# A change to a kernel

A Trainium2 kernel in raw Bass. Each change is traced through the code before it is run; then its result is given, and at the end why.

## The inputs

From the reference program:

~~~python
kernel_name = 'mk_gnn_ffn_d2_gnn_r8_8cd1f0'
~~~

The reference program's inputs, by name, type and shape:

~~~text
x: float32 [6250, 256]
src: int32 [206250]
dst: int32 [206250]
L0_gnn_W: float32 [256, 256]
L0_gnn_a_left: float32 [8, 32]
L0_gnn_a_right: float32 [8, 32]
L0_ffn_W_gat: float32 [256, 16]
L0_ffn_att_src: float32 [4, 4]
L0_ffn_att_dst: float32 [4, 4]
L0_ffn_b_gat: float32 [16]
L0_ffn_ln_gamma: float32 [16]
L0_ffn_ln_beta: float32 [16]
L0_ffn_W1: float32 [4, 256, 512]
L0_ffn_b1: float32 [4, 512]
L0_ffn_W2: float32 [4, 512, 256]
L0_ffn_b2: float32 [4, 256]
L0_ffn_edge_index: int32 [2, 131072]
L1_gnn_weight: float32 [4, 256, 64]
L1_gnn_att_src: float32 [1, 4, 64]
L1_gnn_att_dst: float32 [1, 4, 64]
L1_gnn_bias: float32 [256]
L1_ffn_router_w: float32 [8, 256]
L1_ffn_w1: float32 [8, 682, 256]
L1_ffn_w2: float32 [8, 256, 682]
L1_ffn_w3: float32 [8, 682, 256]
~~~

## The kernel

This version passes the check below. Parts that the changes do not touch are left out, as marked.

~~~python
from contextlib import ExitStack
import concourse.bass as bass
from concourse import mybir
ALU = mybir.AluOpType
ACT = mybir.ActivationFunctionType
AX = mybir.AxisListType
F32 = mybir.dt.float32
I32 = mybir.dt.int32
ds = bass.ds
P = 128
N = 6250
D = 256
NT = 49
NR = NT * P
NTP = 50
NP = NTP * P
DUMMY = NP
# ... lines 18 to 33 left out
COARSE = 512
class Cfg:
    def __init__(self, name, E, F, RS):
# ... lines 37 to 39 left out
        self.rows = self.total // ROW + 2
# ... lines 41 to 53 left out
    def sb(self, name, shape, dt=F32):
        return self.st.enter_context(self.nc.sbuf_tensor(f"{self.tag}_{name}", shape, dt))
# ... lines 56 to 62 left out
class Count:
    def __init__(self, sem, base=0):
        self.sem, self.base, self.n = sem, base, 0
# ... lines 66 to 69 left out
    def wait(self, eng):
        eng.wait_ge(self.sem, self.base + self.n)
    def link(self, eng, ins):
        self.inc(ins)
        self.wait(eng)
# ... lines 75 to 86 left out
class Sorter:
# ... lines 88 to 107 left out
    def part(self, lo, hi):
        turns = 0
        for i, (s, (n, cur)) in enumerate(zip(self.steps, self.at)):
            if lo <= i < hi:
                yield s, n, cur, turns
            turns += s[0] in ("turn", "back")
    def vector(self, dve, lo=0, hi=1 << 30):
        for s, n, cur, nturn in self.part(lo, hi):
# ... lines 116 to 147 left out
    def tensor(self, pe, lo=0, hi=1 << 30):
        for s, n, cur, nturn in self.part(lo, hi):
# ... lines 150 to 165 left out
    def scalar(self, act, lo=0, hi=1 << 30):
        for s, n, cur, nturn in self.part(lo, hi):
# ... lines 168 to 177 left out
class ListSort:
# ... lines 179 to 181 left out
    def allocate(self, s, S, turned=None):
# ... lines 183 to 187 left out
        self.ids_ready, self.stored, self.ids_stored = s.sem("ids_ready"), s.sem("stored"), s.sem("ids_stored")
# ... lines 189 to 191 left out
    def load(self, eng):
        F, E = self.cfg.F, self.cfg.E
        full, rest = E // F, E % F
        eng.wait_ge(self.cleared, 3)
        for t, src in ((self.ki, self.key), (self.vi, self.payload)):
            eng.dma_start(t[0:full, :], src[0:full * F].rearrange("(p f) -> p f", f=F)).then_inc(self.in_place, 16)
            if rest:
                eng.dma_start(t[full:full + 1, 0:rest], src[full * F:E].rearrange("(p f) -> p f", p=1)).then_inc(self.in_place, 16)
        eng.dma_start(self.copies[:, self.cfg.total:self.cfg.rows * ROW], self.zeros[:, :]).then_inc(self.stored, 16)
    def store(self, nc, eng):
        F = self.cfg.F
        eng.wait_ge(self.stored, 16)
        eng.wait_ge(self.cmp_done, self.so.total)
        eng.dma_start(self.words.rearrange("(p f) -> p f", f=F), self.result[:, :]).then_inc(self.stored, 16)
        with nc.allow_non_contiguous_dma(reason="one word in 512"):
            eng.dma_start(self.firsts.rearrange("(p f) -> p f", p=P),
                          self.result[:, :].rearrange("p (f c) -> p f c", c=COARSE)[:, :, 0]).then_inc(self.stored, 16)
        eng.wait_ge(self.ids_ready, 1)
        for c in range(COPIES):
            at = ROW - c * SKIP
            eng.dma_start(self.copies[c, at:at + self.cfg.total].rearrange("(p f) -> p f", f=F), self.ids).then_inc(self.ids_stored, 16)
    def wait_words(self, eng):
        eng.wait_ge(self.stored, 16 * 3)
    def wait_stored(self, eng):
        eng.wait_ge(self.stored, 16 * 3)
        eng.wait_ge(self.ids_stored, 16 * COPIES)
# ... lines 218 to 255 left out
def rank_nodes(nc, ls, starts, inv, info, ell, S, after=None, done=0, storing=False, beside=None, zero=None):
# ... lines 257 to 264 left out
    with Scope(nc, f"rank{cfg.name}", S["keep"]) as s:
# ... lines 266 to 325 left out
        with nc.Block() as block:
            @block.sync
            def _(sp):
# ... lines 329 to 337 left out
                with nc.allow_non_contiguous_dma(reason="node order"):
                    sp.dma_start(starts[0:NP].rearrange("(t p) -> p t", p=P), start[:, 0:NTP]).then_inc(st_stored, 16)
                sp.dma_start(starts[NP:NP + 1].rearrange("(a b) -> a b", a=1), zero1[:, :]).then_inc(st_stored, 16)
                sp.wait_ge(made, 3)
                with nc.allow_non_contiguous_dma(reason="node order"):
                    sp.dma_start(inv[NR:NP].rearrange("(t p) -> p t", p=P), rank_i[:, NT:NTP]).then_inc(st_stored, 16)
# ... lines 344 to 353 left out
                with sp.Fori(0, left) as i:
# ... lines 355 to 358 left out
                    with nc.allow_non_contiguous_dma(reason="one slot of each list"):
# ... lines 360 to 376 left out
            def _(pool):
# ... lines 378 to 386 left out
                rows = words.rearrange("(r c) -> r c", c=COARSE)
# ... lines 388 to 390 left out
                for i in range(2 * NSEARCH):
                    if i >= 2:
                        pool.wait_ge(counted, (i - 1) * HALF)
                    for v in range(HALF):
                        t = i * HALF + v
                        pool.indirect_dma_start(out=row[i % 2][:, v * COARSE:(v + 1) * COARSE], out_offset=None, in_=rows,
# ... lines 397 to 442 left out
            def _(dve):
# ... lines 444 to 482 left out
                pk.link(dve, dve.tensor_scalar(real[:, :], vrow[:, :], float(N), None, ALU.is_lt))
# ... lines 484 to 541 left out
                def index(g):
# ... lines 543 to 552 left out
                    ix.link(dve, dve.tensor_scalar(cf[:, a:b], ci[:, a:b], float(cfg.rows), None, ALU.mult))
# ... lines 554 to 590 left out
                with dve.Fori(0, left) as i:
# ... lines 592 to 600 left out
                    with dve.Fori(0, n) as w:
# ... lines 602 to 607 left out
                        ws.link(dve, dve.tensor_scalar(wcf[:, :], wc[:, :], float(cfg.rows), None, ALU.mult))
# ... lines 609 to 706 left out
class Stream:
# ... lines 708 to 716 left out
    def rings(self, eng):
        return eng.value_load(self.inf[0:1, I_RINGS:I_RINGS + 1], min_val=1, max_val=self.cfg.max_slots // self.cfg.RS - 2)
    def tile(self, eng, t):
        most = self.cfg.max_slots
        ng = eng.value_load(self.inf[0:1, ds(t + I_NG, 1)], min_val=UNIT, max_val=CH)
        nk = eng.value_load(self.inf[0:1, ds(t + I_NK, 1)], min_val=1, max_val=most)
        c0 = eng.value_load(self.inf[0:1, ds(t + I_C0, 1)], min_val=0, max_val=most)
        k0 = eng.value_load(self.inf[0:1, ds(t + I_K0, 1)], min_val=0, max_val=most)
# ... lines 725 to 727 left out
    def units(self, n):
        return self.nc.s_assert_within(n, 1, CU - 1, skip_runtime_bounds_check_because="a chunk has 8 to 64 slots")
    def entries(self, u1):
        return (u1 + 2) >> 1
    def sync(self, sp):
# ... lines 733 to 738 left out
        with sp.Fori(0, rings) as r:
            for i in range(cfg.RING):
                sp.wait_ge(self.got[i], (r + 1) * (16 * SLOTS))
                sp.sem_inc(self.ready, 1)
                nxt = self.nc.s_assert_within((r + 1) * (cfg.RING * SLOTS) + i * SLOTS, 0, cfg.max_slots - SLOTS,
                                              skip_runtime_bounds_check_because="the list ends in two rings of empty slots")
# ... lines 745 to 761 left out
class Beside:
    def __init__(self, parts=()):
        self.parts = parts
        self.cuts = []
        for ls, lo, hi, first, last in parts:
            n = last - first
            self.cuts.append([lo + (hi - lo) * i // n for i in range(n + 1)])
    def allocate(self, s):
        if self.parts:
            turned = s.ps("words_turned", [P, 2048])
            for ls, lo, hi, first, last in self.parts:
                ls.so.turned = turned
    def begin_vector(self, dve):
        for ls, lo, hi, first, last in self.parts:
            if lo == 0:
                ls.clear(dve)
    def begin_scalar(self, act):
        for ls, lo, hi, first, last in self.parts:
            if lo == 0:
                ls.load(act)
    def vector(self, dve, i):
        for (ls, lo, hi, first, last), cut in zip(self.parts, self.cuts):
            if first <= i < last:
                if lo == 0 and i == first:
                    ls.pack(dve)
                ls.so.vector(dve, cut[i - first], cut[i - first + 1])
                if hi == len(ls.so.steps) and i == last - 1:
                    ls.separate(dve)
    def tensor(self, pe, i):
        for (ls, lo, hi, first, last), cut in zip(self.parts, self.cuts):
            if first <= i < last:
                ls.so.tensor(pe, cut[i - first], cut[i - first + 1])
    def scalar(self, nc, act, i):
        for (ls, lo, hi, first, last), cut in zip(self.parts, self.cuts):
            if first <= i < last:
                ls.so.scalar(act, cut[i - first], cut[i - first + 1])
                if hi == len(ls.so.steps) and i == last - 1:
                    ls.store(nc, act)
    def end_scalar(self, act):
        for ls, lo, hi, first, last in self.parts:
            if hi == len(ls.so.steps):
# ... lines 803 to 805 left out
def over(eng, first, n, body):
    if n == 1:
        body(first)
    else:
        with eng.Fori(0, n) as i:
# ... lines 811 to 1141 left out
class SmallExperts:
    EX, HID, TB = 4, 512, 2
    def __init__(self, xt, w1, b1, w2, b2, y, S):
        self.xt_d, self.w1_d, self.b1_d, self.w2_d, self.b2_d, self.y_d, self.S = xt, w1, b1, w2, b2, y, S
    def allocate(self, nc, s):
        EX, HID = self.EX, self.HID
# ... lines 1148 to 1158 left out
    def first(self, act):
        act.dma_start(self.w1[:, :].rearrange("p (e k n) -> p e k n", e=self.EX, k=2), self.w1_d.rearrange("e (k p) n -> p e k n", p=P)).then_inc(self.weights_in, 16)
        act.dma_start(self.w2[:, :].rearrange("p (e k n) -> p e k n", e=self.EX, k=4), self.w2_d.rearrange("e (k p) n -> p e k n", p=P)).then_inc(self.weights_in, 16)
        with self.nc.allow_non_contiguous_dma(reason="2048 words, one column per part of a hidden layer"):
# ... lines 1163 to 1188 left out
    def vector(self, dve, b):
        W = self.EX * D
        dve.wait_ge(self.y_made, b * 4 + 8)
        dve.wait_ge(self.y_stored, b * 16)
        for u in range(2):
            dve.tensor_tensor(self.ysb[:, u * W:(u + 1) * W], self.yp[:, u * W:(u + 1) * W], self.b2[:, :], ALU.add).then_inc(self.y_copied, 1)
# ... lines 1195 to 1240 left out
class DenseBeside:
    XB, GB = 4, 5
    def __init__(self, nc, k, H, C, x_in, x_out, table, weights, agg=None, inv=None, extra=None):
        self.nc, self.k, self.H, self.C, self.W = nc, k, H, C, H * C + 2 * H if k < 3 else EX
        self.x_in, self.x_out, self.table, self.weights, self.agg, self.inv, self.extra = x_in, x_out, table, weights, agg, inv, extra
        self.steps = ROUNDS + 2
    def allocate(self, s, S):
        k, W = self.k, self.W
# ... lines 1249 to 1251 left out
        if k < 3:
            self.rows = [s.sb(f"rows{i}", [P, U * W]) for i in range(2)]
        self.stats, self.mv, self.rstd, self.eps = s.sb("stats", [P, U * 6]), s.sb("mv", [P, U * 2]), s.sb("rstd", [P, U]), s.sb("eps", [P, 1])
        self.wcat = s.sb("wcat", [P, 2 * W])
# ... lines 1256 to 1327 left out
    def sync(self, sp, j):
# ... lines 1329 to 1347 left out
        if k < 3 and r >= 0:
            sp.wait_ge(self.rows_made, self.CHUNKS * (r + 1))
            sp.dma_start(self.table[r * U * P:(r + 1) * U * P, :].rearrange("(u p) d -> p u d", p=P), self.round3(self.rows[r % 2])).then_inc(self.t_stored[r % 2], 16)
# ... lines 1351 to 1450 left out
    def vector(self, dve, j):
# ... lines 1452 to 1455 left out
        if 0 <= r < ROUNDS:
            x3, xn3 = self.round3(self.x[r % self.XB]), self.round3(self.xn[r % 2])
# ... lines 1458 to 1463 left out
            for u in range(U):
                st.inc(dve.tensor_scalar(xn3[:, u, :], x3[:, u, :], self.mv[:, u * 2:u * 2 + 1], self.rstd[:, u:u + 1], ALU.subtract, ALU.mult))
# ... lines 1466 to 1468 left out
        if r < ROUNDS:
            x3 = self.round3(self.x[r % self.XB])
            dve.wait_ge(self.x_got[r % self.XB], (r // self.XB + 1) * 16)
            if k in (1, 3):
                dve.wait_ge(self.got[r % self.GB], (r // self.GB + 1) * (U * 16))
                st.link(dve, dve.tensor_tensor(x3, x3, self.round3(self.gat[r % self.GB]), ALU.add))
                dve.sem_inc(self.gathered_used, 1)
                if k == 3:
                    st.link(dve, dve.tensor_tensor(x3, x3, self.bias[:, :].unsqueeze(1).to_broadcast([P, U, D]), ALU.add))
                dve.sem_inc(self.summed, 1)
            if k == 2:
                dve.wait_ge(self.y_got[r % 2], (r // 2 + 1) * 16)
                for e in range(4):
                    for u in range(U):
                        st.inc(dve.scalar_tensor_tensor(out=x3[:, u, :], in0=self.y[r % 2][:, (u * 4 + e) * D:(u * 4 + e + 1) * D], scalar=self.prob[:, r * U + u, e:e + 1],
                                                        in1=x3[:, u, :], op0=ALU.mult, op1=ALU.add))
                    st.wait(dve)
                dve.sem_inc(self.summed, 1)
            for u in range(U):
                st.inc(dve.bn_stats(self.stats[:, u * 6:(u + 1) * 6], x3[:, u, :]))
# ... lines 1489 to 1493 left out
    def scalar(self, act, j):
        k, W = self.k, self.W
# ... lines 1496 to 1518 left out
        if r >= 0:
            if k < 3 and r >= 2:
                act.wait_ge(self.t_stored[r % 2], r // 2 * 16)
            w = U // self.CHUNKS * W
            for c in range(self.CHUNKS):
                n = r * self.CHUNKS + c
                act.wait_ge(self.product, n + 1)
                rows = self.rows[r % 2][:, c * w:(c + 1) * w] if k < 3 else self.logits[:, n * w:(n + 1) * w]
                act.activation(rows, self.mp[:, (n % self.MB) * 512:(n % self.MB) * 512 + w], ACT.Copy).then_inc(self.rows_made, 1)
# ... lines 1528 to 1534 left out
    def tensor(self, pe, j):
        k, W = self.k, self.W
# ... lines 1537 to 1551 left out
        if r >= 0:
# ... lines 1553 to 1555 left out
            for c in range(self.CHUNKS):
# ... lines 1557 to 1559 left out
                for u in range(c * per, (c + 1) * per):
                    at = (n % self.MB) * 512 + (u - c * per) * W
                    for kc in range(2):
                        i = (u * 2 + kc) * P
                        mm = pe.matmul(self.mp[:, at:at + W], xt[:, i:i + P], self.wc3[:, kc, :], start=(kc == 0), stop=(kc == 1))
# ... lines 1565 to 1598 left out
def prepare(nc, x, x0, tables, zeroed, S):
    with Scope(nc, "prep") as s:
# ... lines 1601 to 1603 left out
        cleared, filled, stored, step = s.sem("cleared"), s.sem("filled"), s.sem("stored"), s.sem("step")
        rest = N - (NT - 1) * P
        n = 0
        with nc.Block() as block:
# ... lines 1608 to 1617 left out
            def _(sp):
                st = Count(stored)
                st.inc(sp.dma_start(x0[0:(NT - 1) * P, :].rearrange("(a b) d -> a (b d)", a=P), x[0:(NT - 1) * P, :].rearrange("(a b) d -> a (b d)", a=P)), 16)
                st.inc(sp.dma_start(x0[(NT - 1) * P:N, :], x[(NT - 1) * P:N, :]), 16)
                sp.wait_ge(cleared, 1)
                st.inc(sp.dma_start(x0[N:N + 75, :], z[0:75, 0:D]), 16)
                st.inc(sp.dma_start(x0[N + 75:NP, :], z[0:75, 0:D]), 16)
# ... lines 1625 to 1633 left out
EX = 8
# ... lines 1635 to 1637 left out
MT = (2 * N + EX * (P - 1)) // P
SPARE = MT * P
LT = MT + 4
class EmptySlots:
# ... lines 1642 to 1646 left out
    def gpsimd(self, pool):
        pool.iota(self.dest[:, :], [[P, LT]], base=2 * NP, channel_multiplier=1).then_inc(self.made, 1)
    def vector(self, dve):
        fl = Count(self.filled)
        fl.link(dve, dve.memset(self.entry[:, :, :], NP - 1))
# ... lines 1652 to 1737 left out
def dispatch(nc, slots, w13t, w2t, R, S):
    with Scope(nc, "dispatch", S["keep"]) as s:
# ... lines 1740 to 1753 left out
        with nc.Block() as block:
# ... lines 1755 to 1781 left out
            def _(dve):
# ... lines 1783 to 1789 left out
                st.inc(dve.tensor_scalar(real[:, :], node[:, :], float(N), None, ALU.is_lt))
                st.inc(dve.tensor_scalar(fake[:, :], node[:, :], float(N), None, ALU.is_ge))
# ... lines 1792 to 1808 left out
                for c in range(2):
                    st.inc(dve.tensor_copy(entry[:, c, :, 0], node[:, :]))
                    st.inc(dve.tensor_scalar(entry[:, c, :, 1], node[:, :], float(c * NP), None, ALU.add))
# ... lines 1812 to 1827 left out
def experts(nc, xn, slots, yc, R, S):
    HC = HID // 2
    B = 3
    with Scope(nc, "experts", S["keep"]) as s:
# ... lines 1832 to 1842 left out
        with nc.Block() as block:
# ... lines 1844 to 1848 left out
            def _(pool):
                pool.wait_ge(list_in, 16)
                def scatter(t):
                    pool.wait_ge(y_copied, t + 1)
                    pool.indirect_dma_start(out=yc, in_=ysb[t % B][:, :], in_offset=None,
# ... lines 1854 to 1856 left out
                        pool.wait_ge(x_turned, t - B + 1)
                    pool.indirect_dma_start(out=x[t % B][:, :], out_offset=None, in_=xn,
                                            in_offset=bass.IndirectOffsetOnAxis(ap=lst[:, t * 4:t * 4 + 1], axis=0)).then_inc(x_in[t % B], 16)
                    if t >= B:
                        scatter(t - B)
                for t in range(MT + 1 - B, MT):
                    scatter(t)
                for b in range(B):
                    pool.wait_ge(scattered[b], MT // B * 16)
            @block.tensor
            def _(pe):
                def turn_x(t, b, n):
                    pe.wait_ge(x_in[b], n * 16)
                    pe.wait_ge(xt_made, t)
                    for kc in range(2):
                        mm = pe.transpose(xp[:, kc * P:(kc + 1) * P], x[b][:, kc * P:(kc + 1) * P], S["ident"][:, :])
                    mm.then_inc(x_turned, 1)
                def up(t, at):
                    pe.wait_ge(xt_made, t + 1)
                    for kc in range(2):
                        for c in range(4):
                            rhs = w13[:, ds(at * W13 + (kc * 2 * HID + c * HC), HC)]
                            mm = pe.matmul(hp3[:, c, 0:HC], xt[:, kc * P:(kc + 1) * P], rhs, start=(kc == 0), stop=(kc == 1))
                    mm.then_inc(hidden, 1)
                turn_x(0, 0, 1)
                first = pe.value_load(R["expert"][0:1, 0:1], min_val=0, max_val=EX - 1)
                up(0, first)
                with pe.Fori(0, MT // B) as i:
                    for b in range(B):
                        t = i * B + b
                        e = pe.value_load(R["expert"][0:1, ds(t, 1)], min_val=0, max_val=EX - 1)
                        nxt = pe.value_load(R["expert"][0:1, ds(t + 1, 1)], min_val=0, max_val=EX - 1)
                        turn_x(t + 1, (b + 1) % B, i + (2 if b == B - 1 else 1))
                        pe.wait_ge(h_made, t + 1)
                        pe.wait_ge(ht_made, t * 2)
                        for j, m in enumerate(piece):
                            mm = pe.transpose(htp[0:m, j * P:(j + 1) * P], h[:, j * P:j * P + m], S["ident"][:, :])
                        mm.then_inc(h_turned, 1)
                        up(t + 1, nxt)
                        pe.wait_ge(ht_made, t * 2 + 2)
                        pe.wait_ge(y_copied, t)
                        for j, m in enumerate(piece):
                            mm = pe.matmul(yp[:, 0:D], ht[0:m, j * P:(j + 1) * P], w2[0:m, ds(e * W2 + j * D, D)], start=(j == 0), stop=(j == HJ - 1))
                        mm.then_inc(y_made, 1)
            @block.scalar
            def _(act):
                def copy_x(t):
                    act.wait_ge(x_turned, t + 1)
                    act.wait_ge(hidden, t)
                    act.activation(xt[:, :], xp[:, 0:D], ACT.Copy).then_inc(xt_made, 1)
                def gated(t):
                    act.wait_ge(hidden, t + 1)
                    act.activation(sg[:, :].rearrange("p (c n) -> p c n", c=2), hp3[:, 0:2, 0:HC], ACT.Silu).then_inc(silu, 1)
                copy_x(0)
                gated(0)
                with act.Fori(0, MT) as t:
                    copy_x(t + 1)
                    act.wait_ge(y_made, t)
                    act.wait_ge(h_turned, t + 1)
                    act.activation(ht[:, 0:5 * P], htp[:, 0:5 * P], ACT.Copy).then_inc(ht_made, 1)
                    act.activation(ht[0:HR, 5 * P:], htp[0:HR, 5 * P:6 * P], ACT.Copy).then_inc(ht_made, 1)
                    gated(t + 1)
            @block.vector
            def _(dve):
                def multiply(t):
                    dve.wait_ge(silu, t + 1)
                    dve.wait_ge(h_turned, t)
                    dve.tensor_tensor(h[:, :].rearrange("p (c n) -> p c n", c=2), sg[:, :].rearrange("p (c n) -> p c n", c=2),
                                      hp3[:, 2:4, 0:HC], ALU.mult).then_inc(h_made, 1)
                dve.wait_ge(list_in, 16)
                def step(t, b, stores):
                    multiply(t + 1)
                    dve.wait_ge(y_made, t + 1)
                    if stores is not None:
                        dve.wait_ge(scattered[b], stores * 16)
                    dve.tensor_scalar(ysb[b][:, :], yp[:, 0:D], gate[:, ds(t * 4 + 2, 1)], None, ALU.mult).then_inc(y_copied, 1)
                multiply(0)
                for b in range(B):
                    step(b, b, None)
                with dve.Fori(0, MT // B - 1) as i:
                    for b in range(B):
                        step(i * B + (b + B), b, i + 1)
# ... lines 1939 to 1969 stand in the diff
def dram(nc, name, shape, dt=F32):
    return nc.dram_tensor(name, shape, dt, kind="Internal").ap()
def build(nc, a, out):
    lists = [
        (Cfg("0", 206250, 2048, 96), a["dst"], a["src"], None, 8, 32),
        (Cfg("1", 131072, 1024, 96), a["L0_ffn_edge_index"][1], a["L0_ffn_edge_index"][0], N - 1, 4, 4),
        (Cfg("2", 206250, 2048, 96), a["src"], a["dst"], None, 4, 64),
    ]
    x0, x1, x2, x3 = [dram(nc, f"x{i}", (NP, D)) for i in range(4)]
    xt1 = dram(nc, "xt1", (NTP, P, 2 * P))
    y1 = dram(nc, "y1", (NP, 4 * D))
    tabs, outs, invs, infos, ells, starts = [], [], [], [], [], []
    for i, (cfg, key, payload, clamp, H, C) in enumerate(lists):
        RW = H * C + 2 * H
        tabs.append(dram(nc, f"table{i}", (NP + 1, RW)))
        outs.append(dram(nc, f"agg{i}", (NP, H * C)))
        invs.append(dram(nc, f"inv{i}", (NP,), I32))
        infos.append(dram(nc, f"info{i}", (1, INFO), I32))
        ells.append(dram(nc, f"ell{i}", (P, cfg.max_slots), I32))
        starts.append(dram(nc, f"starts{i}", (NP + 1,)))
    with Scope(nc, "all") as outer:
        S = constants(nc, outer)
        prepare(nc, a["x"], x0, [(tabs[i], lists[i][4]) for i in range(3)], [o[NR:NP, :] for o in outs], S)
        sorts = [ListSort(cfg, key, payload, clamp, dram(nc, f"words{i}", (cfg.total,)), dram(nc, f"firsts{i}", (cfg.total // COARSE,)),
                          dram(nc, f"copies{i}", (COPIES, cfg.rows * ROW), I32))
                 for i, (cfg, key, payload, clamp, H, C) in enumerate(lists)]
        w13t, w2t = dram(nc, "w13t", (EX, P, 4 * HID)), dram(nc, "w2t", (EX, P, HJ * D))
        slots, yc = dram(nc, "slots", (P * LT, 4), I32), dram(nc, "yc", (2 * NP + LT * P, D))
        def rank(i, **more):
            ls = sorts[i]
            rank_nodes(nc, ls, starts[i], invs[i], infos[i], ells[i], S, **more)
        dense = [
            DenseBeside(nc, 0, 8, 32, x0, None, tabs[0],
                        {"w": a["L0_gnn_W"], "neigh": a["L0_gnn_a_left"].rearrange("(a h) c -> a (h c)", a=1), "mine": a["L0_gnn_a_right"].rearrange("(a h) c -> a (h c)", a=1)}),
            DenseBeside(nc, 1, 4, 4, x0, x1, tabs[1],
                        {"w": a["L0_ffn_W_gat"], "neigh": a["L0_ffn_att_src"].rearrange("(a h) c -> a (h c)", a=1), "mine": a["L0_ffn_att_dst"].rearrange("(a h) c -> a (h c)", a=1)},
                        agg=outs[0], inv=invs[0], extra={"xt": xt1}),
            DenseBeside(nc, 2, 4, 64, x1, x2, tabs[2],
                        {"w": a["L1_gnn_weight"], "neigh": a["L1_gnn_att_dst"].rearrange("a h c -> a (h c)"), "mine": a["L1_gnn_att_src"].rearrange("a h c -> a (h c)"),
                         "gamma": a["L0_ffn_ln_gamma"], "beta": a["L0_ffn_ln_beta"], "b_gat": a["L0_ffn_b_gat"]},
                        agg=outs[1], inv=invs[1], extra={"y": y1}),
        ]
        with Scope(nc, "first_sort", S["keep"]) as first:
            sorts[0].allocate(first, S)
            sort_first(nc, sorts[0], S)
            rank(0, storing=True, beside=dense[0], zero=EmptySlots(slots))
        with Scope(nc, "last_sort", S["keep"]) as later:
            sorts[2].allocate(later, S)
            with Scope(nc, "next_sort", S["keep"]) as soon:
                sorts[1].allocate(soon, S)
                share = Beside([(sorts[1], 0, len(sorts[1].so.steps), 0, 17), (sorts[2], 0, EARLY, 17, len(SEGS))])
                aggregate(nc, lists[0][0], 8, 32, tabs[0], infos[0], ells[0], outs[0], True, S, share, SEGS)
            rank(1, after=sorts[2], done=EARLY, beside=dense[1])
        ffn = SmallExperts(xt1, a["L0_ffn_W1"], a["L0_ffn_b1"], a["L0_ffn_W2"], a["L0_ffn_b2"], y1, S)
        aggregate_small(nc, lists[1][0], 4, 4, tabs[1], infos[1], ells[1], outs[1], S, ffn)
        rank(2, beside=dense[2])
        turns = WeightTurns(a["L1_ffn_w1"], a["L1_ffn_w2"], a["L1_ffn_w3"], w13t, w2t, S["ident"])
        aggregate(nc, lists[2][0], 4, 64, tabs[2], infos[2], ells[2], outs[2], False, S, turns, turns.segs)
        xn3 = dram(nc, "xn3", (NP, D))
        R = {"rank": outer.sb("rank", [P, NTP, EX]), "gate": outer.sb("gate", [P, NTP, EX]), "expert": outer.sb("expert", [1, MT + 1], I32)}
        dense_last(nc, DenseBeside(nc, 3, 0, 0, x2, x3, None, {"w": a["L1_ffn_router_w"], "bias": a["L1_gnn_bias"]},
                                   agg=outs[2], inv=invs[2], extra={"xn": xn3, "rank": R["rank"], "gate": R["gate"]}), S)
        with Scope(nc, "mixture", S["keep"]) as mix:
            R.update(w13=mix.sb("w13", [P, EX * W13]), w2=mix.sb("w2", [P, EX * W2]), w_in=mix.sem("w_in"))
            dispatch(nc, slots, w13t, w2t, R, S)
            experts(nc, xn3, slots, yc, R, S)
        finish(nc, x3, yc, out, S)
_ORDER = ["x", "src", "dst", "L0_gnn_W", "L0_gnn_a_left", "L0_gnn_a_right", "L0_ffn_W_gat", "L0_ffn_att_src", "L0_ffn_att_dst",
          "L0_ffn_b_gat", "L0_ffn_ln_gamma", "L0_ffn_ln_beta", "L0_ffn_W1", "L0_ffn_b1", "L0_ffn_W2", "L0_ffn_b2", "L0_ffn_edge_index",
          "L1_gnn_weight", "L1_gnn_att_src", "L1_gnn_att_dst", "L1_gnn_bias", "L1_ffn_router_w", "L1_ffn_w1", "L1_ffn_w2", "L1_ffn_w3"]
def kernel(**inputs):
    import numpy as np
    import concourse.bacc as bacc
    from concourse import mybir as mb
    from concourse.bass_utils import run_bass_kernel_spmd
    nc = bacc.Bacc("TRN2", target_bir_lowering=False, num_devices=1)
    arrays, aps = {}, {}
    for name in _ORDER:
        arr = np.ascontiguousarray(inputs[name])
        arrays[f"in_{name}"] = arr
        aps[name] = nc.dram_tensor(f"in_{name}", arr.shape, mb.dt.from_np(arr.dtype), kind="ExternalInput").ap()
    out = nc.dram_tensor("out", (N, D), mb.dt.float32, kind="ExternalOutput").ap()
# ... lines 2052 to 2054 left out
~~~

## The check

Each version is built for the chip and then run in the instruction-level simulator with its race detector on. The run must end, and the outputs must be finite and agree with the reference within bounds. A version can fail by a data race, a semaphore race, a deadlock, NaN or inf, wrong values, a read of memory that it has not written, or a refusal by the build. The simulator fills memory that was never written with NaN and refuses most reads of bytes that still belong to an earlier tile. The race detector takes semaphore waits and drains, with what follows from them, as order. Queue order serves between TensorE's matmuls and transposes, except in the row-tile case below; on another engine it does not order a compute instruction's write after an earlier compute instruction's read, whatever the distance. It also counts as data races, when nothing orders them, two engines on one PSUM bank and 32-partition quadrant, reads included; two matmuls from different row tiles of one tiling mode into one bank and quadrant; and two Pool instructions in which different Q7 cores both read or both write the same 16 partitions, the cores being counted from each operand's start partition. A wait on an engine's compute instruction covers its earlier compute instructions. Most reads of SBUF or PSUM bytes last written under another tensor's name are refused, padding included.

## Change 1, to the kernel above

~~~diff
--- before.py
+++ after.py
@@ -1939,31 +1939,35 @@
 def finish(nc, x3, yc, out, S):
     A, Q = 50, 5
     L = N // A
+    FULL = L // 16 * 16
     W = A // Q * D
     with Scope(nc, "finish", S["keep"]) as s:
         x, y0, y1 = [s.sb(n, [L, A * D]) for n in ("x", "y0", "y1")]
         came, added, done, stored = [s.sem(f"came{q}") for q in range(Q)], s.sem("added"), s.sem("done"), s.sem("stored")
         def rows(t):
             return t.rearrange("(p a) d -> p (a d)", p=L)
+        def move(eng, to, of, q, sem):
+            for lo, hi in ((0, FULL), (FULL, L)):
+                eng.dma_start(to[lo:hi, q * W:(q + 1) * W], of[lo:hi, q * W:(q + 1) * W]).then_inc(sem, 16)
         with nc.Block() as block:
             @block.scalar
             def _(act):
                 for q in range(Q):
-                    act.dma_start(y0[:, q * W:(q + 1) * W], rows(yc[0:N, :])[:, q * W:(q + 1) * W]).then_inc(came[q], 16)
-                    act.dma_start(y1[:, q * W:(q + 1) * W], rows(yc[NP:NP + N, :])[:, q * W:(q + 1) * W]).then_inc(came[q], 16)
+                    move(act, y0, rows(yc[0:N, :]), q, came[q])
+                    move(act, y1, rows(yc[NP:NP + N, :]), q, came[q])
             @block.sync
             def _(sp):
                 for q in range(Q):
-                    sp.dma_start(x[:, q * W:(q + 1) * W], rows(x3[0:N, :])[:, q * W:(q + 1) * W]).then_inc(came[q], 16)
+                    move(sp, x, rows(x3[0:N, :]), q, came[q])
                 for q in range(Q):
                     sp.wait_ge(done, q + 1)
-                    sp.dma_start(rows(out)[:, q * W:(q + 1) * W], x[:, q * W:(q + 1) * W]).then_inc(stored, 16)
-                sp.wait_ge(stored, Q * 16)
+                    move(sp, rows(out), x, q, stored)
+                sp.wait_ge(stored, Q * 32)
             @block.vector
             def _(dve):
                 for q in range(Q):
                     a, b = q * W, (q + 1) * W
-                    dve.wait_ge(came[q], 48)
+                    dve.wait_ge(came[q], 96)
                     dve.tensor_tensor(y0[:, a:b], y0[:, a:b], y1[:, a:b], ALU.add).then_inc(added, 1)
                     dve.wait_ge(added, q + 1)
                     dve.tensor_tensor(x[:, a:b], x[:, a:b], y0[:, a:b], ALU.add).then_inc(done, 1)
~~~

### Trace

1. The diff has five edits, all inside `finish`.
   - `FULL = L // 16 * 16` is a new Python integer.
   - The helper `move(eng, to, of, q, sem)` is new. It issues two DMAs per call, over rows `(0, FULL)` and `(FULL, L)`, each incrementing `sem` by 16.
   - The scalar block's loads of `y0` and `y1` go through `move`, on `came[q]`.
   - The sync block's loads of `x` and stores to `rows(out)` go through `move`, on `came[q]` and `stored`. The final wait becomes `Q * 32`.
   - The vector wait goes from 48 to 96. The two adds are as before.

2. Constants. N = 6250 and A = 50, so L = 125. `FULL` = 125 // 16 * 16 = 7 * 16 = 112. With Q = 5, W = 50 // 5 * 256 = 2560 columns. The row ranges are 0..112 (112 rows) and 112..125 (13 rows). Together they are exactly 0..125, with no gap and no overlap. Column slices for q = 0, 2, 4 are 0..2560, 5120..7680 and 10240..12800. The last ends at A * D = 12800, so nothing passes the row end.

3. Names. Could `lo`, `hi` or `FULL` shadow something used later? `lo` and `hi` are local to `move`. `L` is only read there, and `FULL` is bound before the helper is defined. The helper takes `q` and `sem` as arguments, so no late binding is involved. `x`, `y0` and `y1` keep their meaning. Each call matches the five parameters: `move(act, y0, rows(yc[0:N, :]), q, came[q])`, `move(act, y1, rows(yc[NP:NP + N, :]), q, came[q])`, `move(sp, x, rows(x3[0:N, :]), q, came[q])` and `move(sp, rows(out), x, q, stored)`.

4. Shapes and addresses. `rows` gives a [125, 12800] view of DRAM whose row step is 12800 elements, since (a d) merges contiguously. For the tail of q = 4 the source starts at 112 * 12800 + 10240 and ends, in row 124, at 124 * 12800 + 12800 = 1,600,000 = 6250 * 256. That is the exact end of the N rows of `yc[0:N]`. `yc[NP:NP + N]` is the same shape with an offset of 6400 rows and stays inside `yc`. On the SBUF side the destination is `y0[112:125, 10240:12800]`, 13 partitions by 2560, which matches. The partition dimension is dim 0 in both pieces and the last dimension is contiguous.

5. Is a DMA of 13 partitions starting at partition 112 legal, and does it give a full 16? The operands are SBUF and DRAM, float32 on both sides with no cast, issued from the scalar and sync queues, which are HWDGE. The Trainium skill's DMA page says k is the largest number up to 16 that divides both slowest dims: 16 for 112 rows and 13 for 13 rows. It adds that the sequencer writes the remaining 16 − k at once. For the tail this gives 3 immediate increments and 13 on landing, 16 in total. Each piece is 112 or 13 rows of 10240 bytes, far from 65,535 descriptors per engine.

6. Can the early increments let the vector engine through too soon? `came[q]` receives, for one q, 2 from `y0`, 2 from `y1` and 2 from `x`, so six DMAs times 16 = 96. `dve.wait_ge(came[q], 96)` asks for all of it. Any missing engine of any piece leaves the value at 95 or less. The three early increments of each of the three tails count only toward the same total. At q = 0, q = 2 and q = 4 the semaphore is a different one, each with its own six DMAs, so no later chunk can fill the count. The semaphore hazard of two DMAs in flight sharing a count arises only for a wait below the total.

7. Could 96 be unreachable? The scalar block issues its twenty DMAs with no wait in front. The sync block issues its ten `x` pieces before its first `sp.wait_ge(done, q + 1)`. So nothing the vector engine produces is required for any load, and each `came[q]` reaches 96.

8. Vector order. At q = 0: wait 96, add y1 into y0, `added` = 1, wait 1, add y0 into x, `done` = 1. At q = 4: `added` = 5 and `done` = 5. The adds span all 125 partitions of columns a..b, and every one of those bytes was written by the two pieces, partitions 0..111 and 112..124. No partition is read unwritten. All operands start at partition 0, so no quadrant difference appears.

9. Stores. After `done` >= q + 1, sync issues `rows(out)[0:112, ...]` from `x[0:112, ...]` and then the tail. Both pieces read what the second add wrote, and that add's increment is what the wait sees. Does the tail need its own wait? It stands after the same wait on the same issuing engine, and the sequencer reaches it only after the wait has passed. The two stores write disjoint DRAM rows, and later column chunks are disjoint too, so their missing mutual order is harmless. No later instruction writes x columns of chunk q.

10. Final count. `stored` gets 5 * 2 * 16 = 160, and `sp.wait_ge(stored, Q * 32)` waits for 160. That is the total, so all ten stores have landed before the block ends. Waiting for 80 would have been a fault; the line was changed with the loop.

11. Other writers. Could a load of `yc` or `x3` run before its producer? The split issues inside the same block positions as the old loads. `experts` ends its Pool stream with `pool.wait_ge(scattered[b], MT // B * 16)`, ahead of `finish`. The body of `Scope` is among the lines left out; the diff moves no read across its boundary.

12. Space. The three tiles remain [125, 12800] float32, 51,200 bytes each per partition, and the semaphore list is unchanged. No growth.

13. Weighing. Every new access has matching shapes, the two ranges tile the 125 rows, and both changed waits equal the full sums. The riskiest new access is the 13-row tail, whose semaphore receives three increments before any data lands; `dve.wait_ge(came[q], 96)` closes it for the loads and `sp.wait_ge(stored, Q * 32)` for the stores. The forecast is that the version passes.

Verdict before the run: it passes the check (chance of passing: 96 in 100).

### Result

The version passed the check. It also gave the right result on a Trainium2 chip.

## Why change 1 passed

A near version produced NaN or inf:

~~~text
NonfiniteError: yc has 7680 nan elements, 2.34375%
~~~

From that version to this one:

~~~diff
--- before.py
+++ after.py
@@ -1938,26 +1938,29 @@
                         step(i * B + (b + B), b, i + 1)
 def finish(nc, x3, yc, out, S):
-    A, Q = NP // P, 5
-    L, FULL = N // A, P - 16
+    A, Q = 50, 5
+    L = N // A
+    FULL = L // 16 * 16
     W = A // Q * D
     with Scope(nc, "finish", S["keep"]) as s:
-        x, y0, y1 = [s.sb(n, [P, A * D]) for n in ("x", "y0", "y1")]
+        x, y0, y1 = [s.sb(n, [L, A * D]) for n in ("x", "y0", "y1")]
         came, added, done, stored = [s.sem(f"came{q}") for q in range(Q)], s.sem("added"), s.sem("done"), s.sem("stored")
         def rows(t):
-            return t.rearrange("(p a) d -> p (a d)", a=A)
+            return t.rearrange("(p a) d -> p (a d)", p=L)
+        def move(eng, to, of, q, sem):
+            for lo, hi in ((0, FULL), (FULL, L)):
+                eng.dma_start(to[lo:hi, q * W:(q + 1) * W], of[lo:hi, q * W:(q + 1) * W]).then_inc(sem, 16)
         with nc.Block() as block:
             @block.scalar
             def _(act):
                 for q in range(Q):
-                    act.dma_start(y0[:, q * W:(q + 1) * W], rows(yc[0:NP, :])[:, q * W:(q + 1) * W]).then_inc(came[q], 16)
-                    act.dma_start(y1[:, q * W:(q + 1) * W], rows(yc[NP:2 * NP, :])[:, q * W:(q + 1) * W]).then_inc(came[q], 16)
+                    move(act, y0, rows(yc[0:N, :]), q, came[q])
+                    move(act, y1, rows(yc[NP:NP + N, :]), q, came[q])
             @block.sync
             def _(sp):
                 for q in range(Q):
-                    sp.dma_start(x[:, q * W:(q + 1) * W], rows(x3)[:, q * W:(q + 1) * W]).then_inc(came[q], 16)
+                    move(sp, x, rows(x3[0:N, :]), q, came[q])
                 for q in range(Q):
                     sp.wait_ge(done, q + 1)
-                    sp.dma_start(rows(out)[0:FULL, q * W:(q + 1) * W], x[0:FULL, q * W:(q + 1) * W]).then_inc(stored, 16)
-                    sp.dma_start(rows(out)[FULL:L, q * W:(q + 1) * W], x[FULL:L, q * W:(q + 1) * W]).then_inc(stored, 16)
+                    move(sp, rows(out), x, q, stored)
                 sp.wait_ge(stored, Q * 32)
             @block.vector
@@ -1965,5 +1968,5 @@
                 for q in range(Q):
                     a, b = q * W, (q + 1) * W
-                    dve.wait_ge(came[q], 48)
+                    dve.wait_ge(came[q], 96)
                     dve.tensor_tensor(y0[:, a:b], y0[:, a:b], y1[:, a:b], ALU.add).then_inc(added, 1)
                     dve.wait_ge(added, q + 1)
~~~

The place most easily broken is the row extent of the `yc` loads. `yc` is allocated with `2 * NP + LT * P` rows, and each half holds NP = 6400, of which N = 6250 are nodes. The version reads `rows(yc[0:N, :])` and `rows(yc[NP:NP + N, :])` with `p=L`, so 125 partitions of 50 rows end exactly at row 6250 of each half.

The near version took `rows(yc[0:NP, :])` and `rows(yc[NP:2 * NP, :])` over 128 partitions. Partitions 125 to 127 then cover rows 6250 to 6399. One column chunk is 128 * 2560 = 327,680 elements. The last three partitions hold 3 * 2560 = 7680, and 7680 / 327,680 = 2.34375%, which is the message. Those padding rows had been written by nothing. The rule is the check's: memory never written is NaN. Which half the message meant is not stated; likely the first one loaded.

The split itself holds because the six DMAs of a chunk add up to 6 * 16 = 96, the value in `dve.wait_ge(came[q], 96)`, and the ten stores to `Q * 32` = 160. By the Trainium skill's DMA page, only the full count shows that the data has landed.

The trace in hindsight. The forecast was right. Steps 4, 6 and 10 decided it: the views end at 1,600,000 = 6250 * 256, each chunk waits for 96, and the stores for 160. Step 4 used the end at row N only as a bound; it did not ask whether rows 6250 to 6399 of `yc` were ever written, which is what the near version ran into. Step 11 rested on left-out lines for the body of `Scope`, and the scatter's index lines are left out too. The pass settles in the simulator that rows 0 to 6249 of both halves are written before the loads, and the reported chip run gave the right result as well.

To carry over. When a change re-tiles the rows of a padded DRAM tensor, multiply partitions by rows per partition and compare with the rows that were really written, not with the allocated size; then recount every wait for the new number of DMAs.
